# A change to a kernel

A Trainium2 kernel in Tile. Each change is traced through the code before it is run; then its result is given, and at the end why.

## The inputs

The reference program's inputs, by name, type and shape:

~~~text
x: float32 [4, 16, 16, 1024]
L0_conv_Wq: float32 [1024, 1024]
L0_conv_Wk: float32 [1024, 256]
L0_conv_Wv: float32 [1024, 256]
L0_conv_q_gamma: float32 [1024]
L0_conv_q_beta: float32 [1024]
L0_conv_q_mean: float32 [1024]
L0_conv_q_var: float32 [1024]
L0_conv_v_gamma: float32 [256]
L0_conv_v_beta: float32 [256]
L0_conv_v_mean: float32 [256]
L0_conv_v_var: float32 [256]
L0_conv_rel_pos_emb: float32 [31, 31, 256, 1]
L1_attn_W_attn: float32 [3072, 1024]
L1_attn_b_attn: float32 [3072]
L1_attn_W_proj: float32 [1024, 1024]
L1_attn_b_proj: float32 [1024]
L1_ffn_gate_w: float32 [1024, 8]
L1_ffn_gate_b: float32 [8]
L1_ffn_expert_w: float32 [8, 1024, 1024]
L1_ffn_expert_b: float32 [8, 1024]
~~~

## The kernel

This version passes the check below.

~~~python
from contextlib import ExitStack
import concourse.bass as bass
import concourse.tile as tile
from concourse import mybir
from concourse.bass import ts
from concourse.masks import make_causal_mask, make_identity, make_upper_triangular
from concourse._compat import with_exitstack
F32 = mybir.dt.float32
I32 = mybir.dt.int32
AF = mybir.ActivationFunctionType
ALU = mybir.AluOpType
AX = mybir.AxisListType
PSUM = bass.MemoryType.PSUM
P = 128
C = 1024
NC = C // P
B = 4
M = 256
TOK = B * M
NT = TOK // P
HEADS0 = 4
BH = B * HEADS0
SIDE = 16
REL = 2 * SIDE - 1
GROUP = 32
H = 16
D = C // H
NPAIR = H // 2
E = 8
HALF = 512
BN_EPS = 0.001
EPS = 1e-5
NEG = -1e29
THRESHOLD = 0.1
SLOTS = 5 * P
Q = 4
@with_exitstack
def kernel_body(
    ctx: ExitStack,
    tc: tile.TileContext,
    x: bass.AP,
    xT: bass.AP,
    Wq: bass.AP,
    Wk: bass.AP,
    Wv: bass.AP,
    q_gamma: bass.AP,
    q_beta: bass.AP,
    q_mean: bass.AP,
    q_var: bass.AP,
    v_gamma: bass.AP,
    v_beta: bass.AP,
    v_mean: bass.AP,
    v_var: bass.AP,
    embT: bass.AP,
    W_attnT: bass.AP,
    b_qk: bass.AP,
    b_v: bass.AP,
    W_projT: bass.AP,
    b_proj: bass.AP,
    gate_w: bass.AP,
    gate_b: bass.AP,
    expert_w: bass.AP,
    expert_b: bass.AP,
    out: bass.AP,
):
    nc = tc.nc
    const = ctx.enter_context(tc.tile_pool(name="const", bufs=1))
    xpool = ctx.enter_context(tc.tile_pool(name="xpool", bufs=1))
    big = ctx.enter_context(tc.tile_pool(name="big", bufs=2))
    wpool = ctx.enter_context(tc.tile_pool(name="wpool", bufs=2))
    small = ctx.enter_context(tc.tile_pool(name="small", bufs=4))
    ps = ctx.enter_context(tc.tile_pool(name="ps", bufs=3, space=PSUM))
    def big_tile(name):
        return big.tile([P, NC, TOK], F32, tag="big", name=name)
    def w_tile(name, *parts, pool=None):
        w = (pool or wpool).tile([P, NC, HALF], F32, tag="w", name=name)
        at = 0
        for part in parts:
            n = part.shape[1]
            nc.sync.dma_start(w[:, :, at : at + n], part.rearrange("(c p) n -> p c n", p=P))
            at += n
        return w
    def mm(name):
        return ps.tile([P, HALF], F32, tag="mm", name=name)
    def tr(name):
        return ps.tile([P, HALF], F32, tag="tr", name=name)
    def inverse_root(dst, var, eps):
        nc.vector.tensor_scalar(dst, var, eps, None, ALU.add)
        nc.scalar.activation(dst, dst, AF.Sqrt)
        nc.vector.reciprocal(dst, dst)
    ident = const.tile([P, P], F32, tag="ident", name="ident")
    make_identity(nc, ident)
    xs = [xpool.tile([P, C], F32, tag=f"x{t}", name=f"x{t}") for t in range(NT)]
    with ExitStack() as layer0:
        l0 = layer0.enter_context(tc.tile_pool(name="l0", bufs=1))
        xn = big_tile("xn")
        for c in range(NC):
            nc.sync.dma_start(xn[:, c, :], xT[ts(c, P), :])
        w_kv = w_tile("w_kv", Wk, Wv)
        vp = l0.tile([P, 4, 2], F32, tag="vp", name="vp")
        for i, a in enumerate((v_gamma, v_beta, v_mean, v_var)):
            nc.gpsimd.dma_start(vp[:, i, :], a)
        emb = l0.tile([P, 2, REL, REL], F32, tag="emb", name="emb")
        nc.gpsimd.dma_start(emb.rearrange("p c i j -> p c (i j)"), embT)
        for t in range(NT):
            nc.scalar.dma_start(xs[t], x[ts(t, P), :])
        v_T = l0.tile([P, 2, TOK], F32, tag="v_T", name="v_T")
        lc = l0.tile([P, B, 2, M], F32, tag="lc", name="lc")
        q0 = big.tile([P, 2, SIDE, SIDE, BH], F32, tag="big", name="q0")
        with tc.tile_pool(name="proj", bufs=1) as proj, tc.tile_pool(name="projw", bufs=2) as projw:
            average = proj.tile([P, P], F32, tag="average", name="average")
            nc.vector.memset(average, 0.0)
            for g in range(P // GROUP):
                nc.vector.memset(average[ts(g, GROUP), ts(g, GROUP)], 1.0 / GROUP)
            for c in range(NC):
                stats = small.tile([P, B, 6], F32, tag="gn_stats", name=f"gn_stats{c}")
                mv = small.tile([P, B, 2], F32, tag="gn_mv", name=f"gn_mv{c}")
                for b in range(B):
                    nc.vector.bn_stats(stats[:, b, :], xn[:, c, ts(b, M)])
                    nc.vector.bn_aggr(mv[:, b, :], stats[:, b, :])
                pm = tr(f"gn_pm{c}")
                nc.tensor.matmul(pm[:, :B], average, mv[:, :, 0], start=True, stop=True)
                mean = small.tile([P, B], F32, tag="gn_mean", name=f"gn_mean{c}")
                nc.vector.tensor_copy(mean, pm[:, :B])
                spread = small.tile([P, B], F32, tag="gn_spread", name=f"gn_spread{c}")
                nc.vector.tensor_sub(spread, mv[:, :, 0], mean)
                nc.vector.tensor_mul(spread, spread, spread)
                nc.vector.tensor_add(spread, spread, mv[:, :, 1])
                pv = tr(f"gn_pv{c}")
                nc.tensor.matmul(pv[:, :B], average, spread, start=True, stop=True)
                rstd = small.tile([P, B], F32, tag="gn_rstd", name=f"gn_rstd{c}")
                inverse_root(rstd, pv[:, :B], EPS)
                for b in range(B):
                    nc.vector.tensor_scalar(
                        xn[:, c, ts(b, M)],
                        xn[:, c, ts(b, M)],
                        mean[:, b : b + 1],
                        rstd[:, b : b + 1],
                        ALU.subtract,
                        ALU.mult,
                    )
            inverse_root(vp[:, 3, :], vp[:, 3, :], BN_EPS)
            nc.vector.tensor_mul(vp[:, 0, :], vp[:, 0, :], vp[:, 3, :])
            nc.vector.tensor_mul(vp[:, 2, :], vp[:, 2, :], vp[:, 0, :])
            nc.vector.tensor_sub(vp[:, 1, :], vp[:, 1, :], vp[:, 2, :])
            q_scale = proj.tile([P, C], F32, tag="q_scale", name="q_scale")
            q_shift = proj.tile([P, C], F32, tag="q_shift", name="q_shift")
            with tc.tile_pool(name="bn", bufs=1) as bn:
                mean = bn.tile([P, C], F32, tag="q_mean", name="q_mean_sb")
                var = bn.tile([P, C], F32, tag="q_var", name="q_var_sb")
                for t, a in ((q_scale, q_gamma), (q_shift, q_beta), (mean, q_mean), (var, q_var)):
                    nc.gpsimd.dma_start(t, a.partition_broadcast(P))
                inverse_root(var, var, BN_EPS)
                nc.vector.tensor_mul(q_scale, q_scale, var)
                nc.vector.tensor_mul(mean, mean, q_scale)
                nc.vector.tensor_sub(q_shift, q_shift, mean)
            k_T = proj.tile([P, 2, B, 4, 64], F32, tag="k_T", name="k_T")
            for t in range(NT):
                pk = mm(f"pk{t}")
                for c in range(NC):
                    nc.tensor.matmul(
                        pk[:, :M], xn[:, c, ts(t, P)], w_kv[:, c, :M], start=(c == 0), stop=(c == NC - 1)
                    )
                top = small.tile([P, 1], F32, tag="k_top", name=f"k_top{t}")
                nc.vector.tensor_reduce(top, pk[:, :M], AX.X, ALU.max, negate=True)
                k_e = projw.tile([P, M], F32, tag="k_e", name=f"k_e{t}")
                total = small.tile([P, 1], F32, tag="k_total", name=f"k_total{t}")
                nc.scalar.activation(k_e, pk[:, :M], AF.Exp, bias=top, accum_out=total)
                nc.vector.reciprocal(total, total)
                nc.vector.tensor_scalar(k_e, k_e, total, None, ALU.mult)
                pt = tr(f"pkt{t}")
                for j in range(2):
                    nc.tensor.transpose(pt[:, ts(j, P)], k_e[:, ts(j, P)], ident)
                nc.vector.tensor_copy(
                    k_T[:, :, t // 2, :, ts(t % 2, 32)],
                    pt[:, : 2 * P].rearrange("p (j d k) -> p j k d", j=2, k=4),
                )
            for j in range(2):
                for th in range(2):
                    pv = mm(f"pv{j}_{th}")
                    for c in range(NC):
                        nc.tensor.matmul(
                            pv,
                            w_kv[:, c, M + j * P : M + (j + 1) * P],
                            xn[:, c, ts(th, HALF)],
                            start=(c == 0),
                            stop=(c == NC - 1),
                        )
                    nc.scalar.activation(
                        v_T[:, j, ts(th, HALF)],
                        pv,
                        AF.Identity,
                        bias=vp[:, 1, j : j + 1],
                        scale=vp[:, 0, j : j + 1],
                    )
            for kc in range(2):
                w_q = w_tile(f"w_q{kc}", Wq[:, ts(kc, HALF)])
                for t in range(NT):
                    pq = mm(f"pq{kc}_{t}")
                    for c in range(NC):
                        nc.tensor.matmul(
                            pq, xn[:, c, ts(t, P)], w_q[:, c, :], start=(c == 0), stop=(c == NC - 1)
                        )
                    q_s = projw.tile([P, HALF], F32, tag="q_s", name=f"q_s{kc}_{t}")
                    nc.vector.tensor_mul(q_s, pq, q_scale[:, ts(kc, HALF)])
                    for hl in range(2):
                        rows = slice(hl * 64, hl * 64 + 64)
                        for kl in range(2):
                            nc.vector.tensor_add(
                                q0[kl * 64 : kl * 64 + 64, kc, :, :, 2 * t + hl].rearrange("p i j -> p (i j)"),
                                q_s[rows, ts(kl, M)],
                                q_shift[rows, kc * HALF + kl * M : kc * HALF + (kl + 1) * M],
                            )
            for b in range(B):
                pl = mm(f"pl{b}")
                for kc in range(2):
                    for j in range(2):
                        nc.tensor.matmul(
                            pl[:, ts(kc, M)],
                            k_T[:, j, b, 2 * kc : 2 * kc + 2, :].rearrange("p k d -> p (k d)"),
                            v_T[:, j, ts(b, M)],
                            start=(j == 0),
                            stop=(j == 1),
                        )
                nc.scalar.copy(lc[:, b, :, :].rearrange("p k v -> p (k v)"), pl)
        S2 = SIDE // 2
        s0 = big.tile([P, 2, SIDE, SIDE, BH], F32, tag="big", name="s0")
        tpool = layer0.enter_context(tc.tile_pool(name="tpool", bufs=2))
        for R, first, n_i in ((1, 0, 16), (2, 0, 15), (0, 8, 8), (3, 0, 7)):
            rows = min(S2, REL - S2 * R)
            parts = rows * SIDE
            group = 2 if n_i > S2 else 4
            T = tpool.tile([P, n_i, SIDE, BH], F32, tag="T", name=f"T{R}", padded_shape=[P, SIDE, SIDE, BH])
            for n0 in range(0, SIDE, group):
                pT = mm(f"pT{R}_{n0}")
                out_T = pT[:parts, : group * BH * n_i].rearrange("p (j i h) -> p j i h", j=group, h=BH)
                for g in range(group):
                    nj = n0 + g
                    at = SIDE - 1 - nj
                    window = tpool.tile([P, 2, rows, SIDE], F32, tag="window", name=f"window{R}_{nj}", bufs=4, padded_shape=[P, 2, S2, SIDE])
                    nc.gpsimd.tensor_copy(window, emb[:, :, S2 * R : S2 * R + rows, at : at + SIDE])
                    for kc in range(2):
                        nc.tensor.matmul(
                            out_T[:, g, :, :],
                            window[:, kc, :, :].rearrange("p i j -> p (i j)"),
                            q0[:, kc, first : first + n_i, nj, :],
                            start=(kc == 0),
                            stop=(kc == 1),
                        )
                evict = nc.scalar.copy if n0 // group % 2 == 0 else nc.vector.tensor_copy
                evict(T[:parts, :, n0 : n0 + group, :].rearrange("p i j h -> p j i h"), out_T)
            for i in range(n_i):
                ni = first + i
                start = S2 * R + ni - SIDE + 1
                for mh in range(2):
                    lo, hi = max(start, mh * S2), min(start + rows, mh * S2 + S2)
                    if lo < hi:
                        nc.sync.dma_start(
                            s0[(lo - mh * S2) * SIDE : (hi - mh * S2) * SIDE, mh, ni, :, :],
                            T[(lo - start) * SIDE : (hi - start) * SIDE, i, :, :],
                        )
        for t in range(NT):
            b, nt = divmod(t, 2)
            for hp in range(2):
                py = mm(f"pyc{t}_{hp}")
                for hl in range(2):
                    bh = b * HEADS0 + 2 * hp + hl
                    for kc in range(2):
                        nc.tensor.matmul(
                            py[:, ts(hl, M)],
                            q0[:, kc, ts(nt, S2), :, bh].rearrange("p i j -> p (i j)"),
                            lc[:, b, kc, :],
                            start=(kc == 0),
                            stop=(kc == 1),
                        )
                nc.vector.tensor_add(xs[t][:, ts(hp, HALF)], xs[t][:, ts(hp, HALF)], py)
        for t in range(NT):
            b, nt = divmod(t, 2)
            for hp in range(2):
                py = mm(f"pyp{t}_{hp}")
                for hl in range(2):
                    bh = b * HEADS0 + 2 * hp + hl
                    for mh in range(2):
                        nc.tensor.matmul(
                            py[:, ts(hl, M)],
                            s0[:, mh, ts(nt, S2), :, bh].rearrange("p i j -> p (i j)"),
                            v_T[:, mh, ts(b, M)],
                            start=(mh == 0),
                            stop=(mh == 1),
                        )
                nc.vector.tensor_add(xs[t][:, ts(hp, HALF)], xs[t][:, ts(hp, HALF)], py)
    def layer_norm(pool, t, dst, name):
        stats = small.tile([P, 2, 6], F32, tag="ln_stats", name=f"{name}_stats{t}")
        for j in range(2):
            nc.vector.bn_stats(stats[:, j, :], xs[t][:, ts(j, HALF)])
        mv = small.tile([P, 2], F32, tag="ln_mv", name=f"{name}_mv{t}")
        nc.vector.bn_aggr(mv, stats)
        rstd = small.tile([P, 1], F32, tag="ln_rstd", name=f"{name}_rstd{t}")
        inverse_root(rstd, mv[:, 1:2], EPS)
        ln = pool.tile([P, C], F32, tag="ln", name=f"{name}{t}")
        nc.vector.tensor_scalar(ln, xs[t], mv[:, 0:1], rstd, ALU.subtract, ALU.mult)
        for j in range(2):
            pt = tr(f"{name}_pt{t}_{j}")
            for c in range(4):
                nc.tensor.transpose(pt[:, ts(c, P)], ln[:, (4 * j + c) * P : (4 * j + c + 1) * P], ident)
            to = dst[:, 4 * j : 4 * j + 4, ts(t, P)]
            of = pt.rearrange("p (c n) -> p c n", c=4)
            if j == 0:
                nc.scalar.copy(to, of)
            else:
                nc.vector.tensor_copy(to, of)
    with ExitStack() as attention:
        wpool3 = attention.enter_context(tc.tile_pool(name="wpool3", bufs=1))
        l1 = attention.enter_context(tc.tile_pool(name="l1", bufs=1))
        mask = l1.tile([P, 3, P], F32, tag="mask", name="mask")
        nc.gpsimd.memset(mask[:, 1, :], 0.0)
        make_causal_mask(nc, mask[:, 0, :], NEG)
        make_causal_mask(nc, mask[:, 2, :], NEG)
        bqk = l1.tile([P, 2 * NPAIR], F32, tag="bqk", name="bqk")
        nc.gpsimd.dma_start(bqk, b_qk)
        bv = l1.tile([P, C], F32, tag="bv", name="bv")
        nc.gpsimd.dma_start(bv, b_v.partition_broadcast(P))
        ln1 = big_tile("ln1")
        with tc.tile_pool(name="ln1w", bufs=2) as ln1w:
            bp = ln1w.tile([P, C], F32, tag="bp", name="bp", bufs=1)
            nc.gpsimd.dma_start(bp, b_proj.partition_broadcast(P))
            for t in range(NT):
                layer_norm(ln1w, t, ln1, "ln1")
                nc.gpsimd.tensor_add(xs[t], xs[t], bp)
        l1w = attention.enter_context(tc.tile_pool(name="l1w", bufs=2))
        w_qk, w_v, qk, v1 = {}, {}, {}, {}
        def project_qk(pair, part, th):
            g = pair // 2
            if part == 0 and th == 0:
                if pair % 2 == 0:
                    w_qk[g] = w_tile(f"w_qk{g}", W_attnT[:, ts(g, M)], W_attnT[:, C + g * M : C + (g + 1) * M])
                qk[pair] = l1w.tile([P, 2, TOK], F32, tag="qk", name=f"qk{pair}")
            pq = mm(f"pqk{pair}_{part}_{th}")
            at = part * M + (pair % 2) * P
            for c in range(NC):
                nc.tensor.matmul(
                    pq, w_qk[g][:, c, at : at + P], ln1[:, c, ts(th, HALF)], start=(c == 0), stop=(c == NC - 1)
                )
            n = part * NPAIR + pair
            nc.scalar.activation(
                qk[pair][:, part, ts(th, HALF)], pq, AF.Identity, bias=bqk[:, n : n + 1]
            )
        def project_v(g, tp):
            if tp == 0:
                if g % 2 == 0:
                    w_v[g // 2] = w_tile(f"w_v{g // 2}", W_attnT[:, 2 * C + (g // 2) * HALF : 2 * C + (g // 2 + 1) * HALF], pool=wpool3)
                v1[g] = l1w.tile([P, NT, M], F32, tag="v1", name=f"v1_{g}")
            pv = mm(f"pv1_{g}_{tp}")
            for i in range(2):
                for c in range(NC):
                    nc.tensor.matmul(
                        pv[:, ts(i, M)],
                        ln1[:, c, ts(2 * tp + i, P)],
                        w_v[g // 2][:, c, ts(g % 2, M)],
                        start=(c == 0),
                        stop=(c == NC - 1),
                    )
            nc.vector.tensor_add(
                v1[g][:, 2 * tp : 2 * tp + 2, :],
                pv.rearrange("p (i n) -> p i n", i=2),
                bv[:, ts(g, M)].unsqueeze(1).to_broadcast([P, 2, M]),
            )
        def scores(pair, b):
            psc = ps.tile([P, 2, HALF], F32, tag="sc", name=f"sc{pair}_{b}", bufs=1)
            for qt in (1, 0):
                for h in range(2):
                    part = slice(h * D, h * D + D)
                    nc.tensor.matmul(
                        psc[:, h, qt * P : qt * P + (qt + 1) * P],
                        qk[pair][part, 0, b * M + qt * P : b * M + (qt + 1) * P],
                        qk[pair][part, 1, b * M : b * M + (qt + 1) * P],
                        start=True,
                        stop=True,
                    )
            s = l1w.tile([P, 2, 3 * P], F32, tag="s", name=f"s{pair}_{b}", bufs=3)
            nc.vector.scalar_tensor_tensor(
                s,
                psc[:, :, : 3 * P],
                1.0 / D**0.5,
                mask.rearrange("p a b -> p (a b)").unsqueeze(1).to_broadcast([P, 2, 3 * P]),
                ALU.mult,
                ALU.add,
            )
            top = small.tile([P, 2, 2], F32, tag="top", name=f"top{pair}_{b}")
            total = small.tile([P, 2, 2], F32, tag="total", name=f"total{pair}_{b}")
            for qt in range(2):
                cols = slice(qt * P, qt * P + (qt + 1) * P)
                nc.vector.tensor_reduce(top[:, qt, :], s[:, :, cols], AX.X, ALU.max, negate=True)
                for h in range(2):
                    nc.scalar.activation(
                        s[:, h, cols],
                        s[:, h, cols],
                        AF.Exp,
                        bias=top[:, qt, h : h + 1],
                        accum_out=total[:, qt, h : h + 1],
                    )
            nc.vector.reciprocal(total, total)
            for qt in range(2):
                cols = slice(qt * P, qt * P + (qt + 1) * P)
                nc.gpsimd.tensor_mul(
                    s[:, :, cols],
                    s[:, :, cols],
                    total[:, qt, :].unsqueeze(2).to_broadcast([P, 2, (qt + 1) * P]),
                )
            return s
        def turned(pair, b, s):
            s_T = l1w.tile([P, 2, 3 * P], F32, tag="s_T", name=f"s_T{pair}_{b}")
            for h in range(2):
                pt = tr(f"pst{pair}_{b}_{h}")
                for i in range(3):
                    nc.tensor.transpose(pt[:, ts(i, P)], s[:, h, ts(i, P)], ident)
                nc.scalar.copy(s_T[:, h, :], pt[:, : 3 * P])
            return s_T
        def values(pair, b, s_T):
            g, off = pair // 2, (pair % 2) * P
            pa = mm(f"pa{pair}_{b}")
            for kt in range(2):
                for h in range(2):
                    nc.tensor.matmul(
                        pa[h * D : h * D + D, kt * P : M],
                        v1[g][:, 2 * b + kt, off + h * D : off + (h + 1) * D],
                        s_T[:, h, 2 * kt * P : (kt + 2) * P],
                        start=(kt == 0),
                        stop=(kt == 1),
                    )
            nc.vector.tensor_copy(y_T[:, pair, ts(b, M)], pa[:, :M])
        y_T = big_tile("y_T")
        w_p = []
        projected = set()
        def project_out(t, j):
            if not w_p:
                w_p.extend(w_tile(f"w_p{j}", W_projT[:, ts(j, HALF)]) for j in range(2))
            po = mm(f"po{t}_{j}")
            for c in range(NC):
                nc.tensor.matmul(po, y_T[:, c, ts(t, P)], w_p[j][:, c, :], start=(c == 0), stop=(c == NC - 1))
            nc.vector.tensor_add(xs[t][:, ts(j, HALF)], xs[t][:, ts(j, HALF)], po)
        units = []
        for pair in range(NPAIR):
            for th in range(2):
                for part in range(2):
                    units.append((4 * pair + 2 * th - 1, lambda a=(pair, part, th): project_qk(*a)))
            if pair % 2 == 0:
                for tp in range(4):
                    units.append((4 * pair + tp + 1, lambda a=(pair // 2, tp): project_v(*a)))
        units.sort(key=lambda u: u[0])
        while units[0][0] < 0:
            units.pop(0)[1]()
        last = units[-1][0]
        steps = [(pair, b) for pair in range(NPAIR) for b in range(B)]
        total_units = len(units)
        soft = {}
        for i in range(len(steps) + 2):
            if i >= 2:
                s_T = turned(*steps[i - 2], soft.pop(i - 2))
            left = total_units * (last - i) // (last + 1) if i < last else 0
            while units and (len(units) > left or units[0][0] <= i):
                units.pop(0)[1]()
            if i > last:
                for t in range(2 * (i - last) - 4, 2 * (i - last) - 2):
                    if 0 <= t:
                        project_out(t, 0)
                        projected.add((t, 0))
            if i >= 2:
                values(*steps[i - 2], s_T)
            if i < len(steps):
                soft[i] = scores(*steps[i])
    dram = ctx.enter_context(tc.tile_pool(name="dram", bufs=1, space=bass.MemoryType.DRAM))
    rows = dram.tile([TOK, C], F32, name="rows")
    lists = [dram.tile([TOK, 2], F32, name=f"list{e}") for e in range(E)]
    with tc.tile_pool(name="l2", bufs=1) as l2, tc.tile_pool(name="l2w", bufs=2) as l2w:
        gw = l2.tile([P, NC, E], F32, tag="gw", name="gw")
        nc.gpsimd.dma_start(gw, gate_w.rearrange("(c p) e -> p c e", p=P))
        gb = l2.tile([P, E], F32, tag="gb", name="gb")
        nc.gpsimd.dma_start(gb, gate_b.partition_broadcast(P))
        token_i = l2.tile([P, NT], I32, tag="token_i", name="token_i")
        nc.gpsimd.iota(token_i, pattern=[[P, NT]], base=0, channel_multiplier=1)
        token = l2.tile([P, NT], F32, tag="token", name="token")
        nc.vector.tensor_copy(token, token_i)
        from_end = l2.tile([P, NT, E], F32, tag="from_end", name="from_end")
        nc.vector.tensor_scalar(
            from_end, token.unsqueeze(2).to_broadcast([P, NT, E]), -1.0, TOK - 1.0, ALU.mult, ALU.add
        )
        nc.vector.tensor_scalar(from_end[:, :, 0], from_end[:, :, 0], float(P), None, ALU.subtract)
        quarter = l2.tile([P, 1], F32, tag="quarter", name="quarter")
        for f in range(Q):
            nc.vector.memset(quarter[ts(f, 32), :], float(f))
        before = l2.tile([P, P], F32, tag="before", name="before")
        make_upper_triangular(nc, before, diag=False)
        ones = l2.tile([P, P], F32, tag="ones", name="ones")
        nc.vector.memset(ones, 1.0)
        kept = l2.tile([P, E], F32, tag="kept", name="kept")
        nc.vector.memset(kept, 0.0)
        kept_short = l2.tile([P, 1], F32, tag="kept_short", name="kept_short")
        def expert_weights(e, name):
            w = big_tile(f"{name}{e}")
            for j in range(2):
                nc.sync.dma_start(
                    w[:, :, ts(j, HALF)], expert_w[e][:, ts(j, HALF)].rearrange("(c p) n -> p c n", p=P)
                )
            bias = l2w.tile([P, C], F32, tag="bias", name=f"{name}_bias{e}")
            nc.scalar.dma_start(bias, expert_b[e].partition_broadcast(P))
            return w, bias
        def transpose_rows(row, row_T, name):
            for j in range(2):
                pt = tr(f"{name}_pt{j}")
                for c in range(4):
                    nc.tensor.transpose(pt[:, ts(c, P)], row[:, (4 * j + c) * P : (4 * j + c + 1) * P], ident)
                to = row_T[:, 4 * j : 4 * j + 4, :]
                of = pt.rearrange("p (c n) -> p c n", c=4)
                if j == 0:
                    nc.scalar.copy(to, of)
                else:
                    nc.vector.tensor_copy(to, of)
        def normalise(t):
            stats = small.tile([P, 2, 6], F32, tag="ln_stats", name=f"ln2_stats{t}")
            for j in range(2):
                nc.vector.bn_stats(stats[:, j, :], xs[t][:, ts(j, HALF)])
            mv = small.tile([P, 2], F32, tag="ln_mv", name=f"ln2_mv{t}")
            nc.vector.bn_aggr(mv, stats)
            rstd = small.tile([P, 1], F32, tag="ln_rstd", name=f"ln2_rstd{t}")
            inverse_root(rstd, mv[:, 1:2], EPS)
            row = l2w.tile([P, C], F32, tag="row", name=f"row{t}")
            nc.vector.tensor_scalar(row, xs[t], mv[:, 0:1], rstd, ALU.subtract, ALU.mult)
            row_T = l2w.tile([P, NC, P], F32, tag="row_T", name=f"row_T{t}")
            transpose_rows(row, row_T, f"row{t}")
            by_quarter = l2w.tile([P, C], F32, tag="by_quarter", name=f"by_quarter{t}")
            nc.scalar.copy(
                by_quarter.rearrange("p (f c i) -> p c f i", f=Q, c=NC),
                row.rearrange("p (c f i) -> p c f i", c=NC, f=Q),
            )
            nc.sync.dma_start(rows[ts(t, P), :], by_quarter)
            return row_T
        def route(t, row_T):
            pg = tr(f"pg{t}")
            for c in range(NC):
                nc.tensor.matmul(pg[:, :E], row_T[:, c, :], gw[:, c, :], start=(c == 0), stop=(c == NC - 1))
            listed = small.tile([P, E, 2], F32, tag="listed", name=f"listed{t}")
            nc.vector.tensor_copy(listed[:, :, 0], token[:, t : t + 1].to_broadcast([P, E]))
            gates = listed[:, :, 1]
            top = small.tile([P, 1], F32, tag="g_top", name=f"g_top{t}")
            fix = small.tile([P, 1], F32, tag="g_fix", name=f"g_fix{t}")
            keep = small.tile([P, E], F32, tag="g_keep", name=f"g_keep{t}")
            nc.vector.tensor_add(gates, pg[:, :E], gb)
            nc.vector.tensor_reduce(top, gates, AX.X, ALU.max, negate=True)
            nc.scalar.activation(gates, gates, AF.Exp, bias=top)
            nc.vector.tensor_reduce(top, gates, AX.X, ALU.add)
            nc.vector.reciprocal(top, top)
            nc.vector.tensor_scalar(gates, gates, top, None, ALU.mult)
            nc.vector.tensor_scalar(keep, gates, THRESHOLD, None, ALU.is_ge)
            nc.vector.tensor_mul(gates, gates, keep)
            nc.vector.tensor_reduce(top, gates, AX.X, ALU.add)
            nc.vector.tensor_scalar(fix, top, 0.0, None, ALU.is_equal)
            nc.vector.tensor_add(top, top, fix)
            nc.vector.reciprocal(top, top)
            nc.vector.tensor_scalar(gates, gates, top, None, ALU.mult)
            pp = tr(f"pp{t}")
            nc.tensor.matmul(pp[:, :E], before, keep, start=True, stop=False)
            nc.tensor.matmul(pp[:, :E], ones, kept, start=False, stop=True)
            nc.vector.tensor_add(kept, kept, keep)
            if t == NT - 2:
                nc.vector.tensor_copy(kept_short, kept[:, 0:1])
            place = small.tile([P, E], F32, tag="place", name=f"place{t}")
            nc.vector.tensor_scalar(place, keep, -1.0, 1.0, ALU.mult, ALU.add)
            nc.vector.tensor_mul(place, place, from_end[:, t, :])
            nc.vector.tensor_add(place, place, pp[:, :E])
            at = small.tile([P, 3, E], I32, tag="at", name=f"at{t}")
            nc.vector.tensor_copy(at[:, 0, :], place)
            nc.vector.tensor_scalar(at[:, 1, :], at[:, 0, :], 31, 5, ALU.bitwise_and, ALU.logical_shift_left)
            nc.vector.tensor_scalar(at[:, 2, :], at[:, 0, :], 5, None, ALU.logical_shift_right)
            nc.vector.tensor_tensor(at[:, 0, :], at[:, 1, :], at[:, 2, :], ALU.bitwise_or)
            for e in range(1 if t == NT - 1 else 0, E):
                nc.gpsimd.indirect_dma_start(
                    out=lists[e],
                    out_offset=bass.IndirectOffsetOnAxis(ap=at[:, 0, e : e + 1], axis=0),
                    in_=listed[:, e, :],
                    in_offset=None,
                )
            return listed
        indices = {}
        def read_list(e):
            n = (NT - 1 if e == 0 else NT) * Q
            raw = l2w.tile([P, NT * Q, 2], F32, tag="raw", name=f"raw{e}")
            for f in range(Q):
                nc.sync.dma_start(raw[ts(f, 32), :n, :], lists[e].rearrange("(j k) o -> j k o", j=32)[:, :n, :])
            gather = l2.tile([P, NT * Q], I32, tag=f"gather{e}", name=f"gather{e}")
            nc.vector.tensor_scalar(gather[:, :n], raw[:, :n, 0], float(Q), quarter, ALU.mult, ALU.add)
            slot = l2.tile([P, NT, 2], F32, tag=f"slot{e}", name=f"slot{e}")
            for g in range(Q):
                nc.vector.tensor_copy(slot[ts(g, 32), : n // Q, :], raw[ts(g, 32), g:n:Q, :])
            add = l2.tile([P, NT], I32, tag=f"add{e}", name=f"add{e}")
            nc.vector.tensor_copy(add[:, : n // Q], slot[:, : n // Q, 0])
            indices[e] = gather, add, slot[:, :, 1]
        def weighted(e, gate, row_T, w, bias, name):
            y = l2w.tile([P, C], F32, tag="ye", name=f"{name}_ye", bufs=3)
            for j in range(2):
                pe = mm(f"{name}_pe{j}")
                for c in range(NC):
                    nc.tensor.matmul(pe, row_T[:, c, :], w[:, c, ts(j, HALF)], start=(c == 0), stop=(c == NC - 1))
                nc.vector.tensor_add(y[:, ts(j, HALF)], pe, bias[:, ts(j, HALF)])
                nc.scalar.mul(y[:, ts(j, HALF)], y[:, ts(j, HALF)], gate)
            return y
        def experts(jobs, w, biases, name, dense=None):
            def fetch(e, k):
                row = l2w.tile([P, Q, C // Q], F32, tag="xg", name=f"{name}_xg{e}_{k}", bufs=4)
                table = (rows[: TOK - P, :] if e == 0 else rows).rearrange("t (f c) -> (t f) c", f=Q)
                for g in range(Q):
                    nc.gpsimd.indirect_dma_start(
                        out=row[:, g, :],
                        out_offset=None,
                        in_=table,
                        in_offset=bass.IndirectOffsetOnAxis(
                            ap=indices[e][0][:, k * Q + g : k * Q + g + 1], axis=0
                        ),
                    )
                return row
            def turn(e, k, row):
                row_T = l2w.tile([P, NC, P], F32, tag="xg_T", name=f"{name}_xg_T{e}_{k}", bufs=3)
                nc.vector.transpose(
                    row_T.rearrange("p c (g j) -> p g c j", g=Q), row.rearrange("p g (c i) -> p g c i", c=NC)
                )
                return row_T
            fetched = [(*job, fetch(*job)) for job in jobs[:2]]
            if dense:
                dense()
            ready = [turn(*fetched[0])]
            for n, (e, k) in enumerate(jobs):
                if n == 0 or jobs[n - 1][0] != e:
                    if e + 1 < E:
                        w[e + 1], biases[e + 1] = expert_weights(e + 1, name)
                if n + 2 < len(jobs):
                    fetched.append((*jobs[n + 2], fetch(*jobs[n + 2])))
                if n + 1 < len(jobs):
                    ready.append(turn(*fetched[n + 1]))
                gate = indices[e][2][:, k : k + 1]
                y = weighted(e, gate, ready[n], w[e], biases[e], f"{name}{e}_{k}")
                to = out[: TOK - P, :] if e == 0 else out
                nc.gpsimd.indirect_dma_start(
                    out=to,
                    out_offset=bass.IndirectOffsetOnAxis(ap=indices[e][1][:, k : k + 1], axis=0),
                    in_=y,
                    in_offset=None,
                    compute_op=ALU.add,
                )
        w0, bias0 = expert_weights(0, "w_e")
        for t in range(NT):
            if (t, 0) not in projected:
                project_out(t, 0)
            if t:
                row_T = normalise(t - 1)
            project_out(t, 1)
            if t:
                route(t - 1, row_T)
                nc.sync.dma_start(out[ts(t - 1, P), :], xs[t - 1])
        read_list(0)
        last = normalise(NT - 1)
        def last_tile():
            gates = route(NT - 1, last)
            y = weighted(0, gates[:, 0, 1:2], last, w0, bias0, "dense")
            nc.vector.tensor_add(xs[NT - 1], xs[NT - 1], y)
            nc.sync.dma_start(out[ts(NT - 1, P), :], xs[NT - 1])
            for e in range(1, E):
                read_list(e)
            pn = tr("pn")
            nc.tensor.matmul(pn[:, :E], ones, kept, start=True, stop=True)
            need = l2.tile([P, E], F32, tag="need", name="need")
            nc.vector.tensor_copy(need, pn[:, :E])
            pn0 = tr("pn0")
            nc.tensor.matmul(pn0[:, 0:1], ones, kept_short, start=True, stop=True)
            nc.vector.tensor_scalar(need[:, 0:1], pn0[:, 0:1], float(P), None, ALU.add)
            most = l2.tile([P, 1], F32, tag="most", name="most")
            nc.vector.tensor_reduce(most, need, AX.X, ALU.max)
            nc.vector.tensor_copy(most_i, most)
        most_i = l2.tile([P, 1], I32, tag="most_i", name="most_i")
        S = SLOTS // P
        jobs = [(e, k) for e in range(E) for k in range(S - 1 if e == 0 else S)]
        experts(jobs, {0: w0}, {0: bias0}, "w_e", last_tile)
        count = nc.values_load(most_i[0:1, 0:1])
        with tc.If(count > SLOTS):
            w0, bias0 = expert_weights(0, "w_r")
            jobs = [(e, k) for e in range(E) for k in (range(S - 1, NT - 1) if e == 0 else range(S, NT))]
            experts(jobs, {0: w0}, {0: bias0}, "w_r")
def _laid_out(inputs):
    import numpy as np
    def get(name):
        return np.asarray(inputs[name])
    def columns(a):
        return a.reshape(-1, P).T
    x = get("x").reshape(TOK, C)
    w_attn, b_attn = get("L1_attn_W_attn"), get("L1_attn_b_attn")
    emb = get("L0_conv_rel_pos_emb").reshape(REL * REL, 64, 2, 2).transpose(3, 1, 2, 0)
    return {
        "x": x,
        "xT": x.T,
        "Wq": get("L0_conv_Wq"),
        "Wk": get("L0_conv_Wk"),
        "Wv": get("L0_conv_Wv"),
        "q_gamma": get("L0_conv_q_gamma"),
        "q_beta": get("L0_conv_q_beta"),
        "q_mean": get("L0_conv_q_mean"),
        "q_var": get("L0_conv_q_var"),
        "v_gamma": columns(get("L0_conv_v_gamma")),
        "v_beta": columns(get("L0_conv_v_beta")),
        "v_mean": columns(get("L0_conv_v_mean")),
        "v_var": columns(get("L0_conv_v_var")),
        "embT": emb.reshape(P, 2, REL * REL),
        "W_attnT": w_attn.T,
        "b_qk": columns(b_attn[: 2 * C]),
        "b_v": b_attn[2 * C :],
        "W_projT": get("L1_attn_W_proj").T,
        "b_proj": get("L1_attn_b_proj"),
        "gate_w": get("L1_ffn_gate_w"),
        "gate_b": get("L1_ffn_gate_b"),
        "expert_w": get("L1_ffn_expert_w"),
        "expert_b": get("L1_ffn_expert_b"),
    }
def kernel(**inputs):
    import numpy as np
    import concourse.bacc as bacc
    from concourse.bass_utils import run_bass_kernel_spmd
    nc = bacc.Bacc("TRN2", target_bir_lowering=False, num_devices=1)
    arrays, args = {}, []
    for name, a in _laid_out(inputs).items():
        a = np.ascontiguousarray(a)
        arrays[f"in_{name}_dram"] = a
        args.append(nc.dram_tensor(f"in_{name}_dram", a.shape, mybir.dt.from_np(a.dtype), kind="ExternalInput").ap())
    args.append(nc.dram_tensor("out_0_dram", (TOK, C), F32, kind="ExternalOutput").ap())
    with tile.TileContext(nc) as tc:
        kernel_body(tc, *args)
    r = run_bass_kernel_spmd(nc, [arrays], core_ids=[0])
    return r.results[0]["out_0_dram"].reshape(B, SIDE, SIDE, C)
~~~

## The check

Each version is built for the chip and then run in the instruction-level simulator with its race detector on. The run must end, and the outputs must be finite and agree with the reference within bounds. A version can fail by a data race, a semaphore race, a deadlock, NaN or inf, wrong values, a read of memory that it has not written, or a refusal by the build. The simulator fills memory that was never written with NaN and refuses most reads of bytes that still belong to an earlier tile. Tile gives a tile its slot at its first write; tiles of one tag take their slots in the order in which the code first writes them, while other ready work may be reordered; a deadlock over slots is found when the kernel is built. The race detector takes semaphore waits and drains, with what follows from them, as order. Queue order serves between TensorE's matmuls and transposes, except in the row-tile case below; on another engine it does not order a compute instruction's write after an earlier compute instruction's read, whatever the distance. It also counts as data races, when nothing orders them, two engines on one PSUM bank and 32-partition quadrant, reads included; two matmuls from different row tiles of one tiling mode into one bank and quadrant; and two Pool instructions in which different Q7 cores both read or both write the same 16 partitions, the cores being counted from each operand's start partition. A wait on an engine's compute instruction covers its earlier compute instructions. Most reads of SBUF or PSUM bytes last written under another tensor's name are refused, padding included.

## Change 1, to the kernel above

~~~diff
--- before.py
+++ after.py
@@ -431,7 +431,6 @@
             nc.vector.tensor_copy(y_T[:, pair, ts(b, M)], pa[:, :M])
         y_T = big_tile("y_T")
         w_p = []
-        projected = set()
         def project_out(t, j):
             if not w_p:
                 w_p.extend(w_tile(f"w_p{j}", W_projT[:, ts(j, HALF)]) for j in range(2))
@@ -460,18 +459,14 @@
             left = total_units * (last - i) // (last + 1) if i < last else 0
             while units and (len(units) > left or units[0][0] <= i):
                 units.pop(0)[1]()
-            if i > last:
-                for t in range(2 * (i - last) - 4, 2 * (i - last) - 2):
-                    if 0 <= t:
-                        project_out(t, 0)
-                        projected.add((t, 0))
+            for t, j in {last + 2: ((0, 0), (1, 0)), last + 3: ((0, 1), (1, 1)), last + 4: ((2, 0), (2, 1))}.get(i, ()):
+                project_out(t, j)
             if i >= 2:
                 values(*steps[i - 2], s_T)
             if i < len(steps):
                 soft[i] = scores(*steps[i])
     dram = ctx.enter_context(tc.tile_pool(name="dram", bufs=1, space=bass.MemoryType.DRAM))
     rows = dram.tile([TOK, C], F32, name="rows")
-    lists = [dram.tile([TOK, 2], F32, name=f"list{e}") for e in range(E)]
     with tc.tile_pool(name="l2", bufs=1) as l2, tc.tile_pool(name="l2w", bufs=2) as l2w:
         gw = l2.tile([P, NC, E], F32, tag="gw", name="gw")
         nc.gpsimd.dma_start(gw, gate_w.rearrange("(c p) e -> p c e", p=P))
@@ -489,6 +484,13 @@
         quarter = l2.tile([P, 1], F32, tag="quarter", name="quarter")
         for f in range(Q):
             nc.vector.memset(quarter[ts(f, 32), :], float(f))
+        count32 = l2.tile([P, 32], I32, tag="count32", name="count32")
+        nc.gpsimd.iota(count32, pattern=[[1, 32]], base=0, channel_multiplier=0)
+        copies = l2.tile([P, Q, 32], F32, tag="copies", name="copies")
+        for g in range(Q):
+            nc.vector.tensor_copy(
+                copies[ts(g, 32), :, :], ident[ts(g, 32), ts(g, 32)].unsqueeze(1).to_broadcast([32, Q, 32])
+            )
         before = l2.tile([P, P], F32, tag="before", name="before")
         make_upper_triangular(nc, before, diag=False)
         ones = l2.tile([P, P], F32, tag="ones", name="ones")
@@ -524,18 +526,18 @@
             nc.vector.bn_aggr(mv, stats)
             rstd = small.tile([P, 1], F32, tag="ln_rstd", name=f"ln2_rstd{t}")
             inverse_root(rstd, mv[:, 1:2], EPS)
-            row = l2w.tile([P, C], F32, tag="row", name=f"row{t}")
+            row = l2w.tile([P, C], F32, tag="ye", name=f"row{t}", bufs=3)
             nc.vector.tensor_scalar(row, xs[t], mv[:, 0:1], rstd, ALU.subtract, ALU.mult)
             row_T = l2w.tile([P, NC, P], F32, tag="row_T", name=f"row_T{t}")
             transpose_rows(row, row_T, f"row{t}")
-            by_quarter = l2w.tile([P, C], F32, tag="by_quarter", name=f"by_quarter{t}")
+            by_quarter = l2w.tile([P, C], F32, tag="xg", name=f"by_quarter{t}", bufs=4)
             nc.scalar.copy(
                 by_quarter.rearrange("p (f c i) -> p c f i", f=Q, c=NC),
                 row.rearrange("p (c f i) -> p c f i", c=NC, f=Q),
             )
             nc.sync.dma_start(rows[ts(t, P), :], by_quarter)
             return row_T
-        def route(t, row_T):
+        def gate(t, row_T):
             pg = tr(f"pg{t}")
             for c in range(NC):
                 nc.tensor.matmul(pg[:, :E], row_T[:, c, :], gw[:, c, :], start=(c == 0), stop=(c == NC - 1))
@@ -558,43 +560,71 @@
             nc.vector.tensor_add(top, top, fix)
             nc.vector.reciprocal(top, top)
             nc.vector.tensor_scalar(gates, gates, top, None, ALU.mult)
+            return listed, keep
+        def place(t, listed, keep):
             pp = tr(f"pp{t}")
             nc.tensor.matmul(pp[:, :E], before, keep, start=True, stop=False)
             nc.tensor.matmul(pp[:, :E], ones, kept, start=False, stop=True)
             nc.vector.tensor_add(kept, kept, keep)
             if t == NT - 2:
                 nc.vector.tensor_copy(kept_short, kept[:, 0:1])
-            place = small.tile([P, E], F32, tag="place", name=f"place{t}")
-            nc.vector.tensor_scalar(place, keep, -1.0, 1.0, ALU.mult, ALU.add)
-            nc.vector.tensor_mul(place, place, from_end[:, t, :])
-            nc.vector.tensor_add(place, place, pp[:, :E])
+            slot = small.tile([P, E], F32, tag="place", name=f"place{t}")
+            nc.vector.tensor_scalar(slot, keep, -1.0, 1.0, ALU.mult, ALU.add)
+            nc.vector.tensor_mul(slot, slot, from_end[:, t, :])
+            nc.vector.tensor_add(slot, slot, pp[:, :E])
             at = small.tile([P, 3, E], I32, tag="at", name=f"at{t}")
-            nc.vector.tensor_copy(at[:, 0, :], place)
-            nc.vector.tensor_scalar(at[:, 1, :], at[:, 0, :], 31, 5, ALU.bitwise_and, ALU.logical_shift_left)
+            nc.vector.tensor_copy(at[:, 0, :], slot)
+            nc.vector.tensor_scalar(at[:, 1, :], at[:, 0, :], 31, None, ALU.bitwise_and)
             nc.vector.tensor_scalar(at[:, 2, :], at[:, 0, :], 5, None, ALU.logical_shift_right)
-            nc.vector.tensor_tensor(at[:, 0, :], at[:, 1, :], at[:, 2, :], ALU.bitwise_or)
+            row, column = (l2w.tile([P, E, 32], F32, tag=f"one{i}", name=f"one{i}_{t}") for i in range(2))
+            for i, one in enumerate((row, column)):
+                nc.vector.tensor_tensor(
+                    one,
+                    count32.unsqueeze(1).to_broadcast([P, E, 32]),
+                    at[:, 1 + i, :].unsqueeze(2).to_broadcast([P, E, 32]),
+                    ALU.is_equal,
+                )
+            entry = l2w.tile([P, E, 2, 32], F32, tag="entry", name=f"entry{t}")
+            for i in range(2):
+                nc.gpsimd.tensor_mul(
+                    entry[:, :, i, :], column, listed[:, :, i].unsqueeze(2).to_broadcast([P, E, 32])
+                )
+            return row, entry
+        lists = ps.tile([P, 2, HALF], F32, tag="sc", name="lists", bufs=1)
+        def list_of(e):
+            return lists[ts(e % Q, 32), int(0 < e <= Q), :64]
+        def enter(t, row, entry):
             for e in range(1 if t == NT - 1 else 0, E):
-                nc.gpsimd.indirect_dma_start(
-                    out=lists[e],
-                    out_offset=bass.IndirectOffsetOnAxis(ap=at[:, 0, e : e + 1], axis=0),
-                    in_=listed[:, e, :],
-                    in_offset=None,
-                )
-            return listed
-        indices = {}
-        def read_list(e):
-            n = (NT - 1 if e == 0 else NT) * Q
-            raw = l2w.tile([P, NT * Q, 2], F32, tag="raw", name=f"raw{e}")
-            for f in range(Q):
-                nc.sync.dma_start(raw[ts(f, 32), :n, :], lists[e].rearrange("(j k) o -> j k o", j=32)[:, :n, :])
-            gather = l2.tile([P, NT * Q], I32, tag=f"gather{e}", name=f"gather{e}")
-            nc.vector.tensor_scalar(gather[:, :n], raw[:, :n, 0], float(Q), quarter, ALU.mult, ALU.add)
-            slot = l2.tile([P, NT, 2], F32, tag=f"slot{e}", name=f"slot{e}")
+                nc.tensor.matmul(
+                    list_of(e),
+                    row[:, e, :],
+                    entry[:, e, :, :].rearrange("p a b -> p (a b)"),
+                    start=(t == 0),
+                    stop=(t == NT - (2 if e == 0 else 1)),
+                )
+        gather = l2.tile([P, E, NT * Q], I32, tag="gather", name="gather")
+        slot = l2.tile([P, E, 2, NT], F32, tag="slot", name="slot")
+        add = l2.tile([P, E, NT], I32, tag="add", name="add")
+        def read_lists(a, b):
+            entries = l2w.tile([P, 2, 64], F32, tag="entries", name=f"entries{a}")
+            if a == 0:
+                nc.vector.tensor_copy(entries[:32, 0, :], lists[:32, 0, :64])
+            else:
+                nc.vector.tensor_copy(entries, lists[:, :, :64])
+            pc = tr(f"pc{a}").rearrange("p (e i s) -> p e i s", e=E, i=2)
+            for e in range(a, b):
+                part = ts(e % Q, 32)
+                nc.tensor.matmul(
+                    pc[:, e, :, :].rearrange("p i s -> p (i s)"),
+                    copies[part, :, :].rearrange("p a b -> p (a b)"),
+                    entries[part, int(0 < e <= Q), :],
+                    start=True,
+                    stop=True,
+                )
+            nc.vector.tensor_scalar(gather[:, a:b, :], pc[:, a:b, 0, :], float(Q), quarter, ALU.mult, ALU.add)
             for g in range(Q):
-                nc.vector.tensor_copy(slot[ts(g, 32), : n // Q, :], raw[ts(g, 32), g:n:Q, :])
-            add = l2.tile([P, NT], I32, tag=f"add{e}", name=f"add{e}")
-            nc.vector.tensor_copy(add[:, : n // Q], slot[:, : n // Q, 0])
-            indices[e] = gather, add, slot[:, :, 1]
+                nc.vector.tensor_copy(slot[ts(g, 32), a:b, :, :], pc[ts(g, 32), a:b, :, g::Q])
+            nc.vector.tensor_copy(add[:, a:b, :], slot[:, a:b, 0, :])
         def weighted(e, gate, row_T, w, bias, name):
             y = l2w.tile([P, C], F32, tag="ye", name=f"{name}_ye", bufs=3)
             for j in range(2):
@@ -614,7 +644,7 @@
                         out_offset=None,
                         in_=table,
                         in_offset=bass.IndirectOffsetOnAxis(
-                            ap=indices[e][0][:, k * Q + g : k * Q + g + 1], axis=0
+                            ap=gather[:, e, k * Q + g : k * Q + g + 1], axis=0
                         ),
                     )
                 return row
@@ -636,35 +666,47 @@
                     fetched.append((*jobs[n + 2], fetch(*jobs[n + 2])))
                 if n + 1 < len(jobs):
                     ready.append(turn(*fetched[n + 1]))
-                gate = indices[e][2][:, k : k + 1]
-                y = weighted(e, gate, ready[n], w[e], biases[e], f"{name}{e}_{k}")
+                y = weighted(e, slot[:, e, 1, k : k + 1], ready[n], w[e], biases[e], f"{name}{e}_{k}")
                 to = out[: TOK - P, :] if e == 0 else out
                 nc.gpsimd.indirect_dma_start(
                     out=to,
-                    out_offset=bass.IndirectOffsetOnAxis(ap=indices[e][1][:, k : k + 1], axis=0),
+                    out_offset=bass.IndirectOffsetOnAxis(ap=add[:, e, k : k + 1], axis=0),
                     in_=y,
                     in_offset=None,
                     compute_op=ALU.add,
                 )
         w0, bias0 = expert_weights(0, "w_e")
-        for t in range(NT):
-            if (t, 0) not in projected:
-                project_out(t, 0)
-            if t:
-                row_T = normalise(t - 1)
-            project_out(t, 1)
-            if t:
-                route(t - 1, row_T)
-                nc.sync.dma_start(out[ts(t - 1, P), :], xs[t - 1])
-        read_list(0)
-        last = normalise(NT - 1)
+        turned_rows, gated, placed = {}, {}, {}
+        def stage(n, t):
+            if n == 0:
+                turned_rows[t] = normalise(t)
+                if t < NT - 1:
+                    nc.sync.dma_start(out[ts(t, P), :], xs[t])
+            elif n == 1:
+                gated[t] = gate(t, turned_rows[t])
+            elif n == 2:
+                placed[t] = place(t, *gated[t])
+            else:
+                enter(t, *placed[t])
+        pieces = [(t, j) for t in range(3, NT) for j in range(2)]
+        turn = {0: 0, 1: 1, 2: 2, 3: 3, 4: 4, 5: 6, 6: 8}
+        for i, piece in enumerate(pieces):
+            project_out(*piece)
+            for t in turn:
+                if 0 <= i - turn[t] < 4:
+                    stage(i - turn[t], t)
+        for n in (2, 3):
+            stage(n, NT - 2)
+        read_lists(0, 1)
+        stage(0, NT - 1)
         def last_tile():
-            gates = route(NT - 1, last)
-            y = weighted(0, gates[:, 0, 1:2], last, w0, bias0, "dense")
+            stage(1, NT - 1)
+            y = weighted(0, gated[NT - 1][0][:, 0, 1:2], turned_rows[NT - 1], w0, bias0, "dense")
             nc.vector.tensor_add(xs[NT - 1], xs[NT - 1], y)
             nc.sync.dma_start(out[ts(NT - 1, P), :], xs[NT - 1])
-            for e in range(1, E):
-                read_list(e)
+            for n in (2, 3):
+                stage(n, NT - 1)
+            read_lists(1, E)
             pn = tr("pn")
             nc.tensor.matmul(pn[:, :E], ones, kept, start=True, stop=True)
             need = l2.tile([P, E], F32, tag="need", name="need")
~~~

### Trace

1. Hunks in order.
- `projected` is removed.
- The attention loop issues `project_out` from a table keyed `last + 2`, `last + 3`, `last + 4`: tiles 0 to 2, tags "w" and "mm", reading `y_T`, writing `xs`.
- The DRAM `lists` are removed.
- New `count32` (I32 iota) and `copies` [P, 4, 32], copied from `ident`.
- `row` moves to tag "ye" (3 slots), `by_quarter` to "xg" (4 slots).
- `route` splits into `gate` and `place`; new tags "one0", "one1", "entry"; a new PSUM tile `lists` [P, 2, 512] on tag "sc"; `enter` accumulates into it; `read_lists` copies it to `entries`, multiplies by `copies` into `pc` (tag "tr") and fills `gather`, `slot`, `add`.
- `fetch` and the scatter read the new index tiles.
- The tile loop becomes `stage`, driven by `pieces` and `turn`; `last_tile` calls `read_lists(1, E)`.

2. Early projections. The largest unit key is 4·7 + 2·1 − 1 = 29 from `project_qk` (`project_v` reaches 24 + 3 + 1 = 28), so `last` = 29 and the table fires at i = 31, 32, 33; the loop runs to 33. Does `project_out(t, j)` read unwritten `y_T`? Tiles 0 and 1 need batch 0 of pair 7, step 28, written by `values` at i = 30. Tile 2 needs step 29, written at i = 31 and read at i = 33. Both writes come earlier in the code. `w_p` takes both "w" slots at i = 31, after `w_qk3` has its last reader, since all units are issued by i = 29. `pieces` holds tiles 3 to 7, both halves, so all 16 projections occur once.

3. Stage order. `pieces` has 10 entries, i = 0..9. Tile 3 is complete at i = 1 and normalised at i = 3; tile 4 complete at 3, normalised at 4; tile 5 at 5 and 6; tile 6 at 7 and 8; tile 7 at 9, then `stage(0, NT - 1)`. Tile 5 runs stages 0..3 at i = 6..9; tile 6 runs stages 0 and 1 at i = 8, 9 and stages 2, 3 after the loop. `place` runs in tile order, so `kept` is the running count and `kept_short` is taken at t = 6. `enter(0)` at i = 3 is the first write of `lists`, with `start=True`.

4. Slots. `row` and `y` both have 4096 bytes per partition, as do `by_quarter` and the [P, 4, 256] fetch tile; sharing removes two tags of 2 × 4 KiB. The additions are near 11 KiB: "one0" and "one1" 2 KiB each, "entry" 4 KiB, "entries" 1 KiB, `gather` 1 KiB, `slot`, `add`, `copies`, `count32` under 1.5 KiB; SBUF use falls. "row_T" has 2 slots: `row_T2` is written at i = 2 after `gate(0)` at i = 1 frees `row_T0`; `row_T7` follows `gate(5)`. "listed" and "g_keep" have 4 slots and live one stage, tile 7 alone longer. "entry" and "one" have 2 slots: at i = 4 the dict order gives `enter(1)` before `place(2)`. PSUM: "mm" 3 banks, "tr" 3, "sc" 2, total 8, and `lists` follows the last `psc`, whose readers precede it. No slot waits on a later instruction.

5. One-hot values. `at[:, 1]` = slot & 31 picks the list partition j and `at[:, 2]` = slot >> 5 the column s, both below 32 for a slot below 1024. `is_equal` on I32 inputs compares values far below 2^24. The matmul `row[:, e, :]` [128, 32] against `entry` [128, 64] gives list[j, (i, s)]; slots of one expert are distinct, so each cell gets one term. Expert 0 fills slots 0..895, columns 0..27; columns 28..31 get zeros and are still written. The Pool `tensor_mul` has all three operands in SBUF from partition 0 over 128 partitions, so each core keeps its own 16; the two calls write disjoint columns.

6. Accumulation groups in `lists`. `lists[ts(e % Q, 32), int(0 < e <= Q), :64]` gives: e = 0 quadrant 0 bank 0; e = 1, 2, 3 quadrants 1, 2, 3 of bank 1; e = 4 quadrant 0 bank 1; e = 5, 6, 7 quadrants 1, 2, 3 of bank 0. Does one `start` clear another group's bits? The Trainium skill, "PSUM — Partial Sum Buffer", gives the zero region as the bank times the quadrants written, and groups in different quadrants as independent. All eight bank-quadrant pairs differ. These matmuls contract over 128 partitions, so they are column tiles of a single row tile. The warning of that page about row tiles bears on step 8.

7. Reads of `lists`. `read_lists(0, 1)` copies `lists[:32, 0, :64]` after the `stop` of expert 0 at t = 6; `enter(7)` skips e = 0 and writes other quadrants. The matmul for e = 0 reads `entries[0:32, 0, :]`, which that copy wrote. `read_lists(1, E)` copies `lists[:, :, :64]`, all eight regions written by then. `entries[part, int(0 < e <= Q), :]` mirrors `list_of`. `pc` is 8 × 2 × 32 = 512 columns, one bank, and only `a:b` is read. `gather` matches the old `raw` layout, and `g::Q` matches `g:n:Q`; each `slot` copy has one PSUM input.

8. Matmuls of `read_lists(1, E)`. `pc = tr(f"pc{a}")` is one tile, one bank. For each e, the stationary `copies[part, :, :]` is [32, 128] and the moving `entries[part, ...]` is [32, 64], both starting at partition 32·(e % 4); the output `pc[:, e, :, :]` covers all 128 partitions, columns 64e..64e + 63. The Trainium skill, "TensorE: Matmul & The Clock Gate", takes the row tile from the operands' start partition and measures such matmuls as running concurrently. The sequence is e = 1 row 32, e = 2 row 64, e = 3 row 96, e = 4 row 0, e = 5 row 32, e = 6 row 64, e = 7 row 96. All have the 32 × 128 tiling mode, and each writes all four quadrants of the same bank. What orders e = 1 and e = 2? Both wait on the same `entries` copy and on `copies`; no instruction of another engine lies between them in the data flow, their columns are disjoint, and between two TensorE writes into one tile Tile supplies queue order alone. The check's rule excludes queue order across row tiles and counts such a pair into one bank and quadrant as a data race. `scores` shows the contrast: its row tiles h = 0, 1 go to separate banks through `psc[:, h, ...]`. `read_lists(0, 1)` has one matmul and no such pair. The values would be right, since each matmul has `start=True, stop=True` on its own columns.

9. Remaining places. The removed scatter and `raw` DMAs take their waits with them; their readers now depend on `gather`, `slot`, `add`, each written per `a:b` range before `fetch` or the scatter reads it: jobs for e = 0 follow `read_lists(0, 1)`, those for e ≥ 1 follow `dense()`. The store of `out` for t < 7 follows both projections of that tile, and tile 7 is stored in `last_tile`. The builder's handling of operands starting at partition 96 and of I32 inputs with an F32 output is not in the printed lines.

10. Weighing. Steps 2 to 7 and 9 close. Step 8 gives a pair of matmuls from different row tiles into the bank of `pc1`, in `last_tile`, which runs unconditionally, so the pair exists on every schedule. A refusal of a new operand form would come earlier, but no printed line shows one. The forecast is a data race, a PSUM bank conflict at e = 1 and e = 2 of `read_lists(1, E)`.

Verdict before the run: it fails with a data race (chance of passing: 10 in 100).

### Result

The version failed with a data race.

~~~text
PsumBankConflict: PSUM bank conflict (core 0): PE WRITE(pc1_4332) and the earlier PE WRITE(pc1_4332) both use PSUM bank 1, partitions 0-31, and nothing orders them: the earlier instruction is PE instruction #1911 and engine PE is only synchronized with PE instructions through #1909. PSUM collision: two Tensor Engine matmuls from different row tiles (stationary operands at SBUF partitions 32 and 64, tiling mode 32x128) write the same PSUM bank quadrant (partitions 0-127 and 0-127) without ordering. The PE array runs different row tiles of one tiling mode concurrently; on trn2 this is NRT error 1004 (PSUM_COLLISION) at 4 or more fp32 columns per matmul and silently wrong sums at 1-2 columns.
Prior Instruction I-4333 :  PE Matmult wait:S[DVE_49]>=823 out=[dt.float32@pc1_4332_set+64:[[512, 128], [1, 64]]] in=[dt.float32@entries1_4330_set+4160:[[128, 32], [1, 64]], dt.float32@copies_3489_set+4096:[[128, 32], [1, 128]]] start_tensor_calc=True stop_tensor_calc=True tile_size=(32, 128) tile_position=(32, 0) 
Current Instruction I-4334 :  PE Matmult out=[dt.float32@pc1_4332_set+128:[[512, 128], [1, 64]]] in=[dt.float32@entries1_4330_set+8256:[[128, 32], [1, 64]], dt.float32@copies_3489_set+8192:[[128, 32], [1, 128]]] start_tensor_calc=True stop_tensor_calc=True tile_size=(32, 128) tile_position=(64, 0) 
~~~

## Trying a fix

Step 8 found it: `pc1_4332`, written from partitions 32 and 64 in tiling mode 32x128, is its e = 1, e = 2 pair. The repair must give these matmuls one row tile. Contracting over 128 partitions with zeros outside each expert's quarter keeps `pc` in one bank; separate banks would exceed PSUM.

~~~diff
--- before.py
+++ after.py
@@ -487,8 +487,9 @@
         count32 = l2.tile([P, 32], I32, tag="count32", name="count32")
         nc.gpsimd.iota(count32, pattern=[[1, 32]], base=0, channel_multiplier=0)
-        copies = l2.tile([P, Q, 32], F32, tag="copies", name="copies")
+        copies = l2.tile([P, Q, Q, 32], F32, tag="copies", name="copies")
+        nc.vector.memset(copies, 0.0)
         for g in range(Q):
             nc.vector.tensor_copy(
-                copies[ts(g, 32), :, :], ident[ts(g, 32), ts(g, 32)].unsqueeze(1).to_broadcast([32, Q, 32])
+                copies[ts(g, 32), g, :, :], ident[ts(g, 32), ts(g, 32)].unsqueeze(1).to_broadcast([32, Q, 32])
             )
         before = l2.tile([P, P], F32, tag="before", name="before")
@@ -614,8 +615,8 @@
             pc = tr(f"pc{a}").rearrange("p (e i s) -> p e i s", e=E, i=2)
             for e in range(a, b):
-                part = ts(e % Q, 32)
+                part = slice(0, 32 if a == 0 else P)
                 nc.tensor.matmul(
                     pc[:, e, :, :].rearrange("p i s -> p (i s)"),
-                    copies[part, :, :].rearrange("p a b -> p (a b)"),
+                    copies[part, e % Q, :, :].rearrange("p a b -> p (a b)"),
                     entries[part, int(0 < e <= Q), :],
                     start=True,
~~~

All seven matmuls into `pc1` now start at partition 0 and contract over 128 rows, so no two row tiles meet. The other quarters add zero times finite entries, since all eight regions of `lists` are written by then; `read_lists(0, 1)` keeps to the 32 rows it copied, avoiding a read of rows that it has not written. `copies` grows from 512 bytes to 2 KiB per partition, within the saving of step 4. A second fault in the later expert code, hidden by the first, is the main remaining risk. Chance of passing: 86 in 100.

The patched version passed the check.

The run confirms that the message is gone and the outputs stay within bounds; the patched version was not run on a chip. The patch cures the fault: every operand of the loop starts at partition 0. It costs 1.5 KiB more per partition for `copies`. The try's "separate banks would exceed PSUM" is false: four tiles of the existing tags "tr" and "mm" would add no bank. Its "The repair must give these matmuls one row tile" is therefore too strict: one bank for each row tile would also keep them apart.

## Why change 1 failed

Two matmuls from different row tiles of one tiling mode into one PSUM bank and quadrant collide unless something beyond queue order orders them. The rule is the check's. The Trainium skill, "PSUM — Partial Sum Buffer", measures error 1004 from 4 fp32 columns upward; these matmuls write 64 each, so a chip would be harmed too (not run). Before the change, `read_list` used DMAs and vector instructions, with no matmul.

The trace in hindsight. Step 8 decided it, with the right cause and the right pair.

Step 7 is false in "`enter(7)` skips e = 0 and writes other quadrants": e = 4 writes quadrant 0 as well, in bank 1, as step 6 lists. The bank keeps it apart from expert 0, so the closure stands.

Step 8's "The values would be right" was not run for the failing version, and a colliding pair gives no such assurance on a chip.

Step 9's doubts rested on unprinted builder behaviour. The failing version's result settles them for the build, which accepted operands at partition 96 and I32 inputs with an F32 output. The pass of the patched version bears out the other closures within the check.

To carry over. When a change adds matmuls whose operands are partition slices starting at 32, 64 or 96, list the PSUM bank and quadrants that each writes. Two different row tiles of one tiling mode into one bank and quadrant collide even on disjoint columns, unless a wait or a drain, or what follows from one, orders them.
